# Two transformer layers: gated linear attention, differential attention, mixtures of experts

A Trainium2 kernel in raw Bass, and a series of changes to it. Each change is traced through the code, then its result is given.

The kernel keeps five instruction lists, pe, dve, act, pool and sp, in `Queues`. Every op carries a list of earlier ops to wait for, and an op that something waits for is marked, so that it increments its engine's semaphore or, for a DMA, one of a rotating set. The first phase walks eight token tiles in a software pipeline, running the `a` stages of tile t between the `b` stages of tile t - 1, with PSUM banks handed around by `take` and `give` and buffer reuse guarded by the lists in `f`. Later phases route tokens through experts, gather the sorted results back by indirect DMA into the YG slots, build split-precision queries and keys in DRAM, and run attention over four rotating QS and KS buffers before the last expert layer.

## The inputs

The reference program's inputs, by name, type and shape:

~~~text
L0_attn_x: float32 [4, 1024, 256]
L0_attn_Wq: float32 [256, 256]
L0_attn_Wk: float32 [256, 256]
L0_attn_Wv: float32 [256, 512]
L0_attn_Wg: float32 [256, 512]
L0_attn_Wgk1: float32 [256, 16]
L0_attn_Wgk2: float32 [16, 256]
L0_attn_bgk2: float32 [256]
L0_attn_Wo: float32 [512, 256]
L0_attn_rms_w: float32 [128]
L0_ffn_ln_gamma: float32 [256]
L0_ffn_ln_beta: float32 [256]
L0_ffn_router_w: float32 [8, 256]
L0_ffn_gate_up_w: float32 [8, 1536, 256]
L0_ffn_down_w: float32 [8, 256, 768]
L0_ffn_shared_gate_up_w: float32 [512, 256]
L0_ffn_shared_down_w: float32 [256, 256]
L1_attn_Wq: float32 [512, 256]
L1_attn_bq: float32 [512]
L1_attn_Wk: float32 [512, 256]
L1_attn_bk: float32 [512]
L1_attn_Wv: float32 [256, 256]
L1_attn_bv: float32 [256]
L1_attn_Wo: float32 [256, 256]
L1_attn_bo: float32 [256]
L1_attn_head_norm_w: float32 [16, 16]
L1_attn_lq1: float32 [16, 16]
L1_attn_lk1: float32 [16, 16]
L1_attn_lq2: float32 [16, 16]
L1_attn_lk2: float32 [16, 16]
L1_ffn_Wr: float32 [256, 8]
L1_ffn_Wi: float32 [8, 256, 256]
L1_ffn_Wo: float32 [8, 256, 256]
~~~

## The kernel

This version passes the check below. Parts that the changes do not touch are left out, as marked.

~~~python
from contextlib import ExitStack
import numpy as np
import concourse.bass as bass
from concourse import mybir
F32 = mybir.dt.float32
BF16 = mybir.dt.bfloat16
F32R = mybir.dt.float32r
I32 = mybir.dt.int32
U32 = mybir.dt.uint32
NT = 71
ALU = mybir.AluOpType
ACT = mybir.ActivationFunctionType
AX = mybir.AxisListType.X
class Op:
    def __init__(self, eng, fn, waits, step=1):
        self.eng, self.fn, self.waits, self.step = eng, fn, waits, step
        self.sem, self.value, self.marked = None, 0, False
def flat(x):
    out = []
    for y in x:
        if isinstance(y, (list, tuple)):
            out += flat(y)
# ... lines 23 to 25 left out
class Queues:
    ENGINES = ("pe", "dve", "act", "pool", "sp")
    def __init__(self, nc, ctx, ndma):
        self.q = {e: [] for e in self.ENGINES}
        self.sem = {e: ctx.enter_context(nc.semaphore(f"done_{e}")) for e in self.ENGINES}
        self.dsem = [ctx.enter_context(nc.semaphore(f"dma{i}")) for i in range(ndma)]
        self.dlast = [None] * ndma
        self.n = 0
        self.isem = [ctx.enter_context(nc.semaphore(f"idma{i}")) for i in range(64)]
# ... lines 35 to 43 left out
    def dma(self, eng, out, in_, *waits):
        k = self.n % len(self.dsem)
        self.n += 1
        waits = flat(waits) + ([self.dlast[k]] if self.dlast[k] else [])
        op = Op(eng, lambda e: e.dma_start(out, in_), waits, 16)
        op.sem, op.marked = self.dsem[k], True
        op.value = 16 + (self.dlast[k].value if self.dlast[k] else 0)
        for w in waits:
            w.marked = True
        self.dlast[k] = op
        self.q[eng].append(op)
        return op
    def idma(self, out, out_off, in_, in_off, *waits):
        k = self.ni % len(self.isem)
        self.ni += 1
        waits = flat(waits) + ([self.ilast[k]] if self.ilast[k] else [])
        op = Op("pool", lambda e: e.indirect_dma_start(out, out_off, in_, in_off), waits, 16)
        op.sem, op.marked = self.isem[k], True
        op.value = 16 + (self.ilast[k].value if self.ilast[k] else 0)
# ... lines 63 to 74 left out
    def barrier(self):
        end = self.last()
        for e in self.ENGINES:
            self.q[e].append(Op(e, None, [o for o in end]))
        for o in end:
            o.marked = True
    def emit(self, nc, ctx):
# ... lines 82 to 89 left out
        for name in self.ENGINES:
            ops = self.q[name]
            def body(e, ops=ops):
                seen = {}
                for o in ops:
# ... lines 95 to 99 left out
                    if o.fn:
                        ins = o.fn(e)
                        if o.marked and o.step:
                            ins.then_inc(o.sem, o.step)
            heads[name](body)
def program(nc, A, out, stages=9, dbg=None):
    with ExitStack() as ctx:
        def sb(name, shape, dt=F32, c=ctx):
            return c.enter_context(nc.sbuf_tensor(name, shape, dt))
        Q = Queues(nc, ctx, 40)
        PS = ctx.enter_context(nc.psum_tensor("PS", [128, 8, 512], F32))
        def pe(fn, *w): return Q.add("pe", fn, *w)
        def dve(fn, *w): return Q.add("dve", fn, *w)
        def act(fn, *w): return Q.add("act", fn, *w)
        def pool(fn, *w): return Q.add("pool", fn, *w)
        def mm(o, l, r, start=True, stop=True, w=(), skip=False):
            return pe(lambda e: e.matmul(o, l, r, start=start, stop=stop, skip_group_check=skip), *w)
        def tr(o, i, w=()):
            n = i.shape[0]
            return pe(lambda e: e.transpose(o, i, IDN[0:n, 0:n]), *w)
        def load(name, dst, src, *w, eng="sp"):
            return Q.dma(eng, dst, src, *w)
        def split(hi, lo, src, e1, e2, *w):
            a = e1(lambda e: e.activation(hi, src, ACT.Copy) if e1 is act else e.tensor_copy(hi, src), *w)
            return [a, e2(lambda e: e.tensor_tensor(lo, src, hi.bitcast(F32), ALU.subtract), a, *w)]
        def mm3(o, lh, ll, rh, rl, start, stop, w=()):
            mm(o, lh, rh, start, False, w)
# ... lines 127 to 129 left out
        def take():
            return banks.pop(0)
        def give(k, *ops):
            banks.append((k, flat(ops)))
        IDN = sb("IDN", [128, 128])
        EPS = sb("EPS", [128, 4])
        ST = sb("ST", [128, 4, 6])
        MV = sb("MV", [128, 4, 2])
        LV = sb("LV", [128, 4])
        RS = sb("RS", [128, 4])
        IREV = sb("IREV", [128, 8])
        GT = [sb(f"GT{i}", [128, 32]) for i in range(2)]
        PI = [sb(f"PI{i}", [128, 32], U32) for i in range(2)]
        XS_D = nc.dram_tensor("xs_sorted", (128 * NT, 256), F32, kind="Internal").ap()
        YS_D = nc.dram_tensor("ys_sorted", (128 * NT, 256), F32, kind="Internal").ap()
        XR_D = nc.dram_tensor("x_resid", (128, 32, 256), F32, kind="Internal").ap()
        l_eps = Q.dma("sp", EPS[:], A["c_eps"])
        l_idn = Q.dma("sp", IDN[:], A["c_idn"])
        l_irev = Q.dma("sp", IREV[:], A["c_irev"])
        def rsqrt(dst, src, tmp, scale, epscol, *w):
            a = act(lambda e: e.activation(tmp, src, ACT.Ln, bias=EPS[:, epscol:epscol + 1], scale=scale), l_eps, *w)
            return act(lambda e: e.activation(dst, tmp, ACT.Exp, scale=-0.5), a)
        def explog():
            act(lambda e: e.preload_act_table_set("natural_log_exp_and_others")).step = 0
        ln_state = {"free": []}
        def layernorm(tiles, outs, *w):
            ops = []
            for i, t in enumerate(tiles):
                a = dve(lambda e, i=i, t=t: e.bn_stats(ST[:, i, :], t), *w, ln_state["free"])
                ops.append(a)
            for i in range(len(tiles)):
                a = dve(lambda e, i=i: e.bn_aggr(MV[:, i, :], ST[:, i, :]), ops[i])
            n = len(tiles)
            r = rsqrt(RS[:, 0:n], MV[:, 0:n, 1], LV[:, 0:n], 1.0, 0, a)
            res = []
            for i, (t, o) in enumerate(zip(tiles, outs)):
                res.append(dve(lambda e, i=i, t=t, o=o: e.tensor_scalar(
                    o, t, MV[:, i, 0:1], RS[:, i:i + 1], ALU.subtract, ALU.mult), r))
            ln_state["free"] = [res[-1]]
            return res
        cA = ExitStack()
        NALL = sb("NALL", [128, 32, 256], F32, cA)
        LGA = sb("LGA", [128, 32, 8], F32, cA)
# ... lines 173 to 176 left out
        with ExitStack() as c1:
            s1 = lambda n, s, d=F32: sb(n, s, d, c1)
            WQ, WK = s1("WQ", [128, 2, 256]), s1("WK", [128, 2, 256])
            WV, WG = s1("WV", [128, 2, 512]), s1("WG", [128, 2, 512])
            W1 = s1("W1", [128, 2, 16])
            W2 = s1("W2", [128, 256])
            WO = s1("WO", [128, 4, 256])
            RMS = s1("RMS", [128, 512])
            GAM, BET = s1("GAM", [128, 256]), s1("BET", [128, 256])
            SGU, SDN = s1("SGU", [128, 2, 512]), s1("SDN", [128, 2, 256])
            RW = s1("RW", [128, 2, 8])
            TRI = s1("TRI", [128, 128])
            MSK = s1("MSK", [128, 128], I32)
            XTS = [s1(f"XTS{i}", [128, 2, 4, 128]) for i in range(2)]
            XS = [s1(f"XS{i}", [128, 4, 256]) for i in range(2)]
            NTT = s1("NTT", [128, 2, 4, 128])
            XG = s1("XG", [128, 512])
            GA, GE, GG = s1("GA", [128, 1024]), s1("GE", [128, 1024]), s1("GG", [128, 1024])
            EP, EM = s1("EP", [128, 2, 512]), s1("EM", [128, 2, 512])
            QG = s1("QG", [128, 2, 2, 512])
            KD, KG = s1("KD", [128, 2, 512]), s1("KG", [128, 2, 512])
            KZ = s1("KZ", [128, 2, 4, 256])
            V = s1("V", [128, 4, 512])
            AT = s1("AT", [128, 16, 128])
            SG = s1("SG", [128, 4, 512])
            Y = s1("Y", [128, 4, 512])
            YT = s1("YT", [128, 16, 128])
            S = s1("S", [128, 2, 2, 4, 128])
            SQ = s1("SQ", [128, 128])
            HS = s1("HS", [128, 2, 512])
            SU = s1("SU", [128, 2, 512])
            SS, SL, SR = s1("SS", [128, 16]), s1("SL", [128, 16]), s1("SR", [128, 16])
            lx, lxs = {}, {}
            def load_xt(t, *w):
                lx[t] = Q.dma("sp", XTS[t % 2][:].rearrange("p k b s -> p (k b) s"), A["xt"][t], *w)
            def load_xs(t, *w):
                lxs[t] = Q.dma("sp", XS[t % 2][:], x_in[:, :, t, :], *w)
            l_w1 = Q.dma("sp", W1[:], A["wgk1"])
            load_xt(0)
            l_w2 = Q.dma("sp", W2[:], A["wgk2"])
            l_q = Q.dma("sp", WQ[:], A["wq0"])
            l_k = Q.dma("sp", WK[:], A["wk0"])
# ... lines 219 to 221 left out
            l_msk = Q.dma("sp", MSK[:], A["c_msk"])
            l_rms = Q.dma("sp", RMS[:], A["rms"])
            l_o = Q.dma("sp", WO[:], A["wo0"])
            load_xt(1)
            load_xs(0)
            load_xs(1)
            l_gam = Q.dma("sp", GAM[:], A["gam"])
            l_bet = Q.dma("sp", BET[:], A["bet"])
            l_rw, l_sg, l_sd = Q.dma("sp", RW[:], A["rw"]), Q.dma("sp", SGU[:], A["sgu"]), Q.dma("sp", SDN[:], A["sdn"])
            z_xg = pool(lambda e: e.memset(XG[:], 1.0))
            z_qg = pool(lambda e: e.memset(QG[:], 0.0))
            z_kz = pool(lambda e: e.memset(KZ[:], 0.0))
            z_at = pool(lambda e: e.memset(AT[:], 0.0))
            z_s = pool(lambda e: e.memset(S[:], 0.0))
            z_na = pool(lambda e: e.memset(NALL[:], 0.0))
            zx = [Q.dma("sp", XS_D[1024 * c:min(1024 * c + 1024, 128 * NT), :].rearrange("(a p) d -> p a d", p=128),
                        NALL[:, 0:min(8, NT - 8 * c), :], z_na) for c in range((NT + 7) // 8)]
            f = {k: [] for k in "xg ga ge gg ep em qg kd kg kz v at sg y yt sr ntt hs su".split()}
            s_ready = [z_s] * 8
            s_read = [[] for _ in range(8)]
            xts_read = {}
            G = {}
            def a1(t):
                XTt = XTS[t % 2]
                xt = [XTt[:, k] for k in range(2)]
                bt = lambda k: PS[:, k, :].rearrange("p (b s) -> p b s", b=4)
                g_ = G[t] = {}
                kb, fr = take()
                mm(PS[0:16, kb, :].rearrange("p (b s) -> p b s", b=4), W1[:, 0, :], xt[0], True, False, [fr, lx[t], l_w1])
                a = mm(PS[0:16, kb, :].rearrange("p (b s) -> p b s", b=4), W1[:, 1, :], xt[1], False, True)
                xg = act(lambda e, kb=kb: e.activation(XG[0:16, :], PS[0:16, kb, :], ACT.Copy), a, z_xg, f["xg"])
                give(kb, xg)
                qk = []
                for W, l in ((WQ, l_q), (WK, l_k)):
                    for h in range(2):
                        kb, fr = take()
                        mm(bt(kb), W[:, 0, 128 * h:128 * h + 128], xt[0], True, False, [fr, l])
                        qk.append((kb, mm(bt(kb), W[:, 1, 128 * h:128 * h + 128], xt[1], False, True)))
                g2 = []
                explog()
                for p in range(2):
                    kb, fr = take()
                    for j in range(2):
                        b = 2 * p + j
                        a = mm(PS[:, kb, 256 * j:256 * j + 256], XG[:, 128 * b:128 * b + 128], W2[:],
                               True, True, [fr, xg, l_w2])
                    f["xg"] = [a]
                    c0 = 512 * p
                    z1 = act(lambda e, kb=kb, c0=c0: e.activation(GA[:, c0:c0 + 512], PS[:, kb, :], ACT.Abs), a, f["ga"])
                    z2 = act(lambda e, c0=c0: e.activation(GE[:, c0:c0 + 512], GA[:, c0:c0 + 512], ACT.Exp, scale=-1.0), z1, f["ge"])
                    z3 = act(lambda e, c0=c0: e.activation(GA[:, c0:c0 + 512], GE[:, c0:c0 + 512], ACT.Ln, bias=EPS[:, 2:3]), z2, l_eps)
                    z4 = dve(lambda e, kb=kb, c0=c0: e.scalar_tensor_tensor(
                        out=GG[:, c0:c0 + 512], in0=PS[:, kb, :], scalar=0.0, in1=GA[:, c0:c0 + 512],
                        op0=ALU.min, op1=ALU.subtract), z3, f["gg"])
                    give(kb, z4)
                    g2.append(z4)
                f["ga"], f["ge"] = g2, [z3]
                g_.update(qk=qk, g2=g2)
            def a1v(t):
                xt = [XTS[t % 2][:, k] for k in range(2)]
                vr = []
                for b in range(4):
                    kb, fr = take()
                    mm(PS[:, kb, :], xt[0][:, b, :], WV[:, 0, :], True, False, [fr, l_v])
                    a = mm(PS[:, kb, :], xt[1][:, b, :], WV[:, 1, :], False, True)
                    a = act(lambda e, kb=kb, b=b: e.activation(V[:, b, :], PS[:, kb, :], ACT.Copy), a, f["v"])
                    give(kb, a)
                    vr.append(a)
                G[t]["vr"] = vr
            def a1g(t):
                XTt = XTS[t % 2]
                sgr = []
                for b in range(4):
                    kb, fr = take()
                    mm(PS[:, kb, :], XTt[:, 0, b, :], WG[:, 0, :], True, False, [fr, l_g])
                    a = mm(PS[:, kb, :], XTt[:, 1, b, :], WG[:, 1, :], False, True)
                    xts_read[t] = [a]
                    a = act(lambda e, kb=kb, b=b: e.activation(SG[:, b, :], PS[:, kb, :], ACT.Silu), a, f["sg"])
                    give(kb, a)
                    a = pool(lambda e, b=b: e.tensor_tensor(SG[:, b, :], SG[:, b, :], RMS[:], ALU.mult), a, l_rms)
                    sgr.append(a)
                explog()
                if t + 2 < 8:
                    load_xt(t + 2, xts_read[t])
                G[t]["sgr"] = sgr
            def a2(t):
                g_ = G[t]
                qk, g2 = g_["qk"], g_["g2"]
                qgr, kdr, kgr = [], [], []
                for h in range(2):
                    kb, fr = take()
                    for b in range(4):
                        a = mm(PS[:, kb, 128 * b:128 * b + 128], GG[:, 256 * b + 128 * h:256 * b + 128 * h + 128], TRI[:],
                               True, True, [fr, g2, l_tri])
                    e1 = act(lambda e, kb=kb, h=h: e.activation(EP[:, h, :], PS[:, kb, :], ACT.Exp), a, f["ep"])
                    e2 = act(lambda e, kb=kb, h=h: e.activation(EM[:, h, :], PS[:, kb, :], ACT.Exp, scale=-1.0), a, f["em"])
                    give(kb, e2)
                    f["gg"] = [a]
                    kq, mq = qk[h]
                    for hh in range(2):
                        r = slice(64 * hh, 64 * hh + 64)
                        a = dve(lambda e, r=r, h=h, hh=hh, kq=kq: e.scalar_tensor_tensor(
                            out=QG[r, h, hh, :], in0=PS[r, kq, :], scalar=0.125, in1=EP[r, h, :],
                            op0=ALU.mult, op1=ALU.mult), e1, mq, z_qg, f["qg"])
                    give(kq, a)
                    qgr.append(a)
                    kk, mk = qk[2 + h]
                    a = dve(lambda e, h=h, kk=kk: e.tensor_tensor(KD[:, h, :], PS[:, kk, :], EM[:, h, :], ALU.mult), e2, mk, f["kd"])
                    give(kk, a)
                    kdr.append(a)
                    lastc = EP[:, h, :].rearrange("p (c s) -> p c s", s=64)[:, :, 63:64].to_broadcast([128, 8, 64])
                    a = pool(lambda e, h=h, lastc=lastc: e.tensor_tensor(
                        KG[:, h, :].rearrange("p (c s) -> p c s", s=64), KD[:, h, :].rearrange("p (c s) -> p c s", s=64),
                        lastc, ALU.mult), a, e1, f["kg"])
                    kgr.append(a)
                f["em"] = kdr
                g_.update(qgr=qgr, kdr=kdr, kgr=kgr)
            def a3(t):
# ... lines 340 to 372 left out
                    kzr.append(a2_)
                f["kg"] = [a]
                g_.update(atr=atr, kzr=kzr)
            def a4(t, between):
                g_ = G[t]
                atr, kzr, kgr, vr, sgr = (g_[k] for k in ("atr", "kzr", "kgr", "vr", "sgr"))
                ob = []
                for b in range(4):
                    kb, fr = take()
                    for hd in range(4):
                        a = mm(PS[:, kb, 128 * hd:128 * hd + 128], AT[:, 4 * b + hd, :], V[:, b, 128 * hd:128 * hd + 128],
                               hd == 0, False, [fr, atr, vr], skip=True)
                    ob.append(kb)
                f["at"] = [a]
                sk = {}
                oend = [None] * 4
                for c in range(2):
                    if c == 1:
                        between()
                    cur, nxt = c, 1 - c
                    for h in range(2):
                        kb, fr = take()
# ... lines 395 to 441 left out
            def b1(t):
                g_ = G[t]
                yr = g_["yr"]
                ytr = []
                for b in range(4):
                    kb, fr = take()
                    for hd in range(4):
                        a = tr(PS[:, kb, 128 * hd:128 * hd + 128], Y[:, b, 128 * hd:128 * hd + 128], [fr, yr[b]])
                    a2_ = act(lambda e, b=b, kb=kb: e.activation(YT[:, 4 * b:4 * b + 4, :], PS[:, kb, :].rearrange("p (h s) -> p h s", h=4), ACT.Copy), a, f["yt"])
                    give(kb, a2_)
                    ytr.append(a2_)
                f["y"] = [a]
                g_["ytr"] = ytr
            def b2(t):
                g_ = G[t]
                ytr = g_["ytr"]
                xs_t = XS[t % 2]
                res = []
                for p in range(2):
                    kb, fr = take()
                    for j in range(2):
                        b = 2 * p + j
                        for hd in range(4):
                            a = mm(PS[:, kb, 256 * j:256 * j + 256], YT[:, 4 * b + hd, :], WO[:, hd, :], hd == 0, hd == 3,
                                   [fr, ytr[b], l_o])
                    a2_ = dve(lambda e, p=p, kb=kb: e.tensor_tensor(
                        xs_t[:, 2 * p:2 * p + 2, :], xs_t[:, 2 * p:2 * p + 2, :],
                        PS[:, kb, :].rearrange("p (b d) -> p b d", b=2), ALU.add), a, lxs[t])
                    give(kb, a2_)
                    res.append(a2_)
                f["yt"] = [a]
                xs = [xs_t[:, b, :] for b in range(4)]
                n1 = layernorm(xs, xs, res)
                n2 = layernorm(xs, [nav[:, b, t, :] for b in range(4)], n1, zx)
                a = pool(lambda e: e.tensor_tensor(nav[:, :, t, :], nav[:, :, t, :], GAM[:].unsqueeze(1).to_broadcast([128, 4, 256]), ALU.mult), n2, l_gam)
                a = pool(lambda e: e.tensor_tensor(nav[:, :, t, :], nav[:, :, t, :], BET[:].unsqueeze(1).to_broadcast([128, 4, 256]), ALU.add), a, l_bet)
                g_.update(n1=n1, nr=a)
            def b3(t):
                g_ = G[t]
                ntr = []
                for k in range(2):
                    kb, fr = take()
                    for b in range(4):
                        a = tr(PS[:, kb, 128 * b:128 * b + 128], nav[:, b, t, 128 * k:128 * k + 128], [fr, g_["nr"]])
                    a = dve(lambda e, k=k, kb=kb: e.tensor_copy(NTT[:, k], PS[:, kb, :].rearrange("p (b s) -> p b s", b=4)), a, f["ntt"])
                    give(kb, a)
                    ntr.append(a)
                g_["ntr"] = ntr
            def b4(t):
                g_ = G[t]
                ntr = g_["ntr"]
                kb, fr = take()
                for b in range(4):
                    mm(PS[:, kb, 8 * b:8 * b + 8], NTT[:, 0, b, :], RW[:, 0, :], True, False, [fr, ntr, l_rw])
                    a = mm(PS[:, kb, 8 * b:8 * b + 8], NTT[:, 1, b, :], RW[:, 1, :], False, True)
                a = dve(lambda e, kb=kb: e.tensor_copy(lgv[:, :, t, :], PS[:, kb, 0:32].rearrange("p (b e) -> p b e", b=4)), a)
                give(kb, a)
                hr = []
                for fx in range(2):
                    ks = []
                    for o in range(2):
                        kb, fr = take()
                        c0 = 256 * o + 128 * fx
                        mm(PS[:, kb, :].rearrange("p (b s) -> p b s", b=4), SGU[:, 0, c0:c0 + 128], NTT[:, 0], True, False, [fr, l_sg])
                        ks.append((kb, mm(PS[:, kb, :].rearrange("p (b s) -> p b s", b=4), SGU[:, 1, c0:c0 + 128], NTT[:, 1], False, True)))
                    (kg, mg), (ku, mu) = ks
                    a1_ = act(lambda e, kg=kg, fx=fx: e.activation(SU[:, fx, :], PS[:, kg, :], ACT.Silu), mg, f["su"])
                    give(kg, a1_)
                    a2_ = dve(lambda e, ku=ku, fx=fx: e.tensor_tensor(HS[:, fx, :], PS[:, ku, :], SU[:, fx, :], ALU.mult), mu, a1_, f["hs"])
                    give(ku, a2_)
                    hr.append(a2_)
                explog()
                f["ntt"], f["su"] = [mu], [a2_]
                g_["hr"] = hr
            def b5(t):
                g_ = G[t]
                xs_t = XS[t % 2]
                for p in range(2):
                    kb, fr = take()
                    for j in range(2):
                        b = 2 * p + j
                        for fx in range(2):
                            a = mm(PS[:, kb, 256 * j:256 * j + 256], HS[:, fx, 128 * b:128 * b + 128], SDN[:, fx, :], fx == 0, fx == 1,
                                   [fr, g_["hr"], l_sd])
                    a2_ = dve(lambda e, p=p, kb=kb: e.tensor_tensor(
                        xs_t[:, 2 * p:2 * p + 2, :], xs_t[:, 2 * p:2 * p + 2, :],
                        PS[:, kb, :].rearrange("p (b d) -> p b d", b=2), ALU.add), a, g_["n1"], g_["nr"])
                    give(kb, a2_)
                f["hs"] = [a]
                st = Q.dma("sp", x_out[:, :, t, :], xs_t[:], a2_)
                if t + 2 < 8:
                    load_xs(t + 2, st)
            for t in range(9):
                now, before = t < 8, t > 0
                if now:
                    a1(t)
                if before:
                    b1(t - 1)
                if now:
                    a2(t)
                    a1v(t)
                if before:
                    b2(t - 1)
                if now:
                    a3(t)
                    a1g(t)
                if before:
                    b3(t - 1)
                if now:
                    a4(t, lambda: b4(t - 1) if t > 0 else None)
                else:
                    b4(t - 1)
                if before:
                    b5(t - 1)
            Q.barrier()
        def finish():
            o = Q.dma("sp", out, X[:], Q.last())
            Q.q["sp"].append(Op("sp", None, [o]))
            if dbg is not None:
                dd = Q.dma("sp", dbg, XT[:], Q.last())
                Q.q["sp"].append(Op("sp", None, [dd]))
            Q.emit(nc, ctx)
        if stages < 2:
            return finish()
        def choose(lg, tag, c, *w):
            b3 = [128, 32, 8]
            LG, PB, OH, T8 = (sb(n + tag, b3, F32, c) for n in ("LG", "PB", "OH", "T8"))
            M1, M2, R1 = (sb(n + tag, [128, 32], F32, c) for n in ("M1", "M2", "R1"))
            up = lambda m: m.unsqueeze(2).to_broadcast(b3)
            a = red(M1[:], lg, ALU.max, *w)
            a = tt(LG[:], lg, up(M1[:]), ALU.subtract, a)
            lg_read = a
            a = act(lambda e: e.activation(PB[:], LG[:], ACT.Exp), a)
            a = red(M2[:], PB[:], ALU.add, a)
            a = dve(lambda e: e.reciprocal(R1[:], M2[:]), a)
            a = tt(PB[:], PB[:], up(R1[:]), ALU.mult, a)
            def top(m, oh, r, a):
                a = red(m[:], PB[:], ALU.max, a)
                a = tt(T8[:], PB[:], up(m[:]), ALU.is_equal, a)
                a = tt(T8[:], T8[:], IREV[:].unsqueeze(1).to_broadcast(b3), ALU.mult, a, l_irev)
                a = red(r[:], T8[:], ALU.max, a)
                return tt(oh[:], T8[:], up(r[:]), ALU.is_equal, a)
            a = top(M1, OH, R1, a)
            a = dve(lambda e: e.scalar_tensor_tensor(out=PB[:], in0=OH[:], scalar=-2.0, in1=PB[:], op0=ALU.mult, op1=ALU.add), a)
            a = top(M2, LG, R1, a)
            return OH, LG, M1, M2, R1, T8, lg_read, a
        tt = lambda o, x, y, op, *w: dve(lambda e: e.tensor_tensor(o, x, y, op), *w)
        red = lambda o, x, op, *w: dve(lambda e: e.tensor_reduce(o, x, AX, op), *w)
        with ExitStack() as c2:
            s2 = lambda n, s, d=F32: sb(n, s, d, c2)
            WALL = s2("WALL", [128, 8 * 4608])
            SLT, ONE = s2("SLT", [128, 128]), s2("ONE", [128, 128])
            CNT = s2("CNT", [128, 104])
            INC = s2("INC", [128, 32, 8])
            TL, IT, BT_ = (s2(n, [128, 8]) for n in ("TL", "IT", "BT_"))
            TE = s2("TE", [128, 72])
            TI = s2("TI", [128, 72], I32)
            PF = s2("PF", [128, 32])
            XI = [s2(f"XI{i}", [128, 256]) for i in range(3)]
            XIT = [s2(f"XIT{i}", [128, 2, 128]) for i in range(2)]
            SI = s2("SI", [128, 768])
            HI = s2("HI", [128, 768])
            HT = s2("HT", [128, 6, 128])
            t8 = lambda m: m.rearrange("p (t e) -> p t e", e=8)
            CC, TOT = t8(SI[:, 0:256]), t8(SI[:, 256:512])
            C32 = SI[:, 512:768].rearrange("p (e t) -> p e t", t=32)
            CT = t8(HI[:, 0:576])
            POS = t8(HT[:].rearrange("p i s -> p (i s)")[:, 0:256])
            YI = [s2(f"YI{i}", [128, 256]) for i in range(2)]
            l_slt, l_cnt = Q.dma("sp", SLT[:], A["c_slt"]), Q.dma("sp", CNT[:], A["c_cnt"])
            l_we = [Q.dma("sp", WALL[:, 4608 * e_:4608 * e_ + 4608], A["we"][e_]) for e_ in range(8)]
            z_one = pool(lambda e: e.memset(ONE[:], 1.0))
            explog()
            OH1, OH2, M1, M2, R1, T8, _, a = choose(LGA[:], "a", c2)
            g_ = tt(R1[:], M2[:], M1[:], ALU.subtract, a)
            g_ = act(lambda e: e.activation(R1[:], R1[:], ACT.Exp), g_)
# ... lines 618 to 671 left out
            def wide(s, off, n):
                return lambda: WALL[:, bass.ds(regs["r"][s % 2] + off, n)]
            def mmr(o, l, get, start, stop, w=()):
                return pe(lambda e: e.matmul(o, l, get(), start=start, stop=stop), *w)
            def expert_of(s):
# ... lines 677 to 734 left out
        PARTS = nc.dram_tensor("parts", (2, 3, 512, 4096), BF16, kind="Internal").ap()
        X = sb("X", [128, 32, 256])
        VP_D = nc.dram_tensor("values", (4, 128, 8, 288), F32, kind="Internal").ap()
        with ExitStack() as c3:
            s3 = lambda n, s, d=F32: sb(n, s, d, c3)
            XH, XO = s3("XH", [128, 2, 4096], F32R), s3("XO", [128, 2, 4096], F32R)
            XL = [s3(f"XL{i}", [128, 4, 256]) for i in range(2)]
            YG = [s3(f"YG{i}", [128, 256]) for i in range(12)]
            ygf = [[] for _ in range(12)]
            xlf = [[], []]
            xtr = {}
            tt = lambda o, x, y, op, *w: dve(lambda e: e.tensor_tensor(o, x, y, op), *w)
            def combine(gI, i):
                xl = XL[gI % 2]
                if i == 0:
                    lxl[gI] = Q.dma("sp", xl[:], XR_D[:, 4 * gI:4 * gI + 4, :], xlf[gI % 2])
                if i < 4:
                    t = 4 * gI + i
                    a = []
                    for k in range(2):
                        z = (2 * t + k) % len(YG)
                        g = gathered.pop(0)
                        src = xl[:, i, :] if k == 0 else X[:, t, :]
                        a = dve(lambda e, t=t, k=k, z=z, src=src: e.scalar_tensor_tensor(
                            out=X[:, t, :], in0=YG[z][:], scalar=GT[k][:, t:t + 1], in1=src, op0=ALU.mult, op1=ALU.add),
                            g, lxl[gI], a)
                        ygf[z] = [a]
                    last_x[0] = a
                    return
                xlf[gI % 2] = [last_x[0]]
                xs = [X[:, 4 * gI + i, :] for i in range(4)]
                n1 = layernorm(xs, xs, last_x[0])
                def turn_x():
                    xr_ = []
                    for k in range(2):
                        kb, fr = take()
                        for i in range(4):
                            a = tr(PS[:, kb, 128 * i:128 * i + 128], xs[i][:, 128 * k:128 * k + 128], [fr, n1])
                        c_ = slice(512 * gI, 512 * gI + 512)
                        h = split(XH[:, k, c_], XO[:, k, c_], PS[:, kb, :], act, dve, a)
                        give(kb, h)
                        xr_ += h
                    xtr[gI] = xr_
                return turn_x
            def gather(t):
                for k in range(2):
                    z = (2 * t + k) % len(YG)
                    gathered.append(Q.idma(YG[z][:], None, YS_D, bass.IndirectOffsetOnAxis(PI[k][:, t:t + 1], 0), ygf[z]))
            gathered, lxl, last_x = [], {}, [None]
            WW = s3("WW", [128, 2, 1024])
            WWH = [s3(f"WWH{i}", [128, 2, 1024], F32R) for i in range(2)]
            WWL = [s3(f"WWL{i}", [128, 2, 1024], F32R) for i in range(2)]
            WV1, BV = s3("WV1", [128, 2, 256]), s3("BV", [128, 256])
            WVH, WVL = s3("WVH", [128, 2, 256], F32R), s3("WVL", [128, 2, 256], F32R)
            VS = s3("VS", [128, 4, 288])
            BB = s3("BB", [128, 2, 2, 4])
            CS = s3("CS", [128, 2, 1024])
            NP = 4
            T1 = [s3(f"TA{i}", [128, 512]) for i in range(NP)]
            T2 = [s3(f"TB{i}", [128, 512]) for i in range(NP)]
            PP = [s3(f"PP{i}", [128, 3, 512], BF16) for i in range(NP)]
            for t in range(6):
                gather(t)
            explog()
            l_v1, l_bv = Q.dma("sp", WV1[:], A["wv1"]), Q.dma("sp", BV[:], A["bv"])
            l_bb, l_cs = Q.dma("sp", BB[:], A["bqk"]), Q.dma("sp", CS[:], A["c_cs"])
            r_ww = []
            for i in range(2):
                l_ww = Q.dma("sp", WW[:], A["wqk"][i], r_ww)
                r_ww.append(split(WWH[i][:], WWL[i][:], WW[:], act, dve, l_ww))
            r_wv = split(WVH[:], WVL[:], WV1[:], act, dve, l_v1)
            z_vs = dve(lambda e: e.memset(VS[:], 1.0))
            tf, pf, vsf = [[] for _ in range(NP)], [[] for _ in range(NP)], [z_vs]
            def rotate(i, b, qi, fb, hf):
# ... lines 809 to 811 left out
                for bank, fx, o in ((ka, fa, 0), (kb, fr, 512)):
                    c = slice(o + 128 * fb, o + 128 * fb + 128)
                    for k in range(2):
                        a = mm3(PS[:, bank, :], WWH[qi][:, k, c], WWL[qi][:, k, c], XH[:, k, ts], XO[:, k, ts],
                                k == 0, k == 1, [fx, r_ww[qi], xtr[2 * b + hf]])
                    if o == 0:
                        am = a
# ... lines 819 to 826 left out
                give(kb, a2)
                r = pool(lambda e: e.tensor_tensor(t1[:], t1[:], t2[:], ALU.add), a1, a2)
                def first():
                    h = act(lambda e: e.activation(pp[:, 0, :], t1[:], ACT.Copy), r, pf[i % NP])
                    return dve(lambda e: e.tensor_tensor(t1[:], t1[:], pp[:, 0, :], ALU.subtract), h)
                def second(d):
                    m = act(lambda e: e.activation(pp[:, 1, :], t1[:], ACT.Copy), d)
                    l = pool(lambda e: e.tensor_tensor(pp[:, 2, :], t1[:], pp[:, 1, :], ALU.subtract), m)
                    tf[i % NP] = [l]
                    w = Q.dma("sp", PARTS[qi, :, 128 * fb:128 * fb + 128, tok:tok + 512].rearrange("c p s -> p c s"), pp[:], l)
# ... lines 837 to 857 left out
            def feeder():
                for gI in range(8):
                    for i in range(4):
                        t = 4 * gI + i
                        if t + 6 < 32:
                            yield lambda t=t, gI=gI, i=i: (combine(gI, i), gather(t + 6))
                        else:
                            yield lambda gI=gI, i=i: combine(gI, i)
                    box = []
                    yield lambda gI=gI, box=box: box.append(combine(gI, 4))
                    yield lambda box=box: box[0]()
            feed = list(feeder())
            for _ in range(12):
                feed.pop(0)()
            i, ends = 0, []
            for b in range(4):
                for qi in range(2):
                    for fb in range(4):
                        for hf in range(2):
                            ends.append([rotate(i, b, qi, fb, hf), None])
                            if i > 0:
                                ends[i - 1][1] = ends[i - 1][0][0]()
# ... lines 880 to 890 left out
        with ExitStack() as c4:
            s4 = lambda n, s, d=F32: sb(n, s, d, c4)
            QS = [s4(f"QS{i}", [128, 4, 1024], BF16) for i in range(4)]
            KS = [s4(f"KS{i}", [128, 4, 1024], BF16) for i in range(4)]
            VP = [s4(f"VP{i}", [128, 8, 288]) for i in range(2)]
            NE_ = 3
            NACC = 1
            E = s4("E", [128, NE_, 4, 512])
            IDB = s4("IDB", [128, 128], BF16)
            MR = s4("MR", [128, 128], BF16)
            WO1 = s4("WO1", [128, 2, 256])
            BO, HN = s4("BO", [128, 256]), s4("HN", [128, 256])
            L1, L2, NL = s4("L1", [128, 16]), s4("L2", [128, 16]), s4("NL", [128, 16])
            NM = [s4(f"NM{i}", [128, 4, 8]) for i in range(2)]
            MP = [s4(f"MP{i}", [32, 3, 128], BF16) for i in range(2)]
            MT = s4("MT", [32, 128])
            OT = s4("OT", [128, 1024])
            OA = [s4("OA", [128, 8, 256])] * 2
            OB = s4("OB", [128, 8, 256])
            RC = s4("RC", [128, 8, 4])
            O1, O2 = s4("O1", [128, 8, 2, 16]), s4("O2", [128, 8, 2, 16])
            MS, ML = s4("MS", [128, 128]), s4("ML", [128, 128])
            LQ = OB[:].rearrange("p i d -> p (i d)").rearrange("p (a d) -> p a d", d=256)
            explog()
            l_m = Q.dma("sp", E[:, 0, 0, 0:128], A["c_mrc"])
            l_idb = act(lambda e: e.activation(IDB[:], IDN[:], ACT.Copy))
            l_mr = act(lambda e: e.activation(MR[:], E[:, 0, 0, 0:128], ACT.Copy), l_m)
            l_o1 = Q.dma("sp", WO1[:], A["wo1"])
            l_bo, l_hn = (Q.dma("sp", d[:], A[n]) for d, n in ((BO, "bo"), (HN, "hn")))
            l_lq = Q.dma("sp", LQ[:, 0:4, :], A["lam"])
            z_k = [(pool if i % 2 else dve)(lambda e, i=i: e.memset(KS[i][96:128], 1.0)) for i in range(4)]
            li = 0.8 - 0.6 * 1.0
            a = dve(lambda e: e.tensor_tensor(LQ[:, 0, :], LQ[:, 0, :], LQ[:, 1, :], ALU.mult), l_lq)
            a2 = dve(lambda e: e.tensor_tensor(LQ[:, 2, :], LQ[:, 2, :], LQ[:, 3, :], ALU.mult), l_lq)
# ... lines 925 to 929 left out
            nl = dve(lambda e: e.scalar_tensor_tensor(out=NL[:], in0=L2[:], scalar=-li, in1=L1[:], op0=ALU.add, op1=ALU.subtract), a)
            hn = dve(lambda e: e.tensor_scalar(HN[:], HN[:], 1.0 - li, None, ALU.mult), l_hn)
            kvread = {}
            fl, ml, vr = {}, {}, {}
            turn = {"n": 0, "free": [[], []]}
            SB = [4, 5, 6] if NACC == 1 else [4, 5]
# ... lines 936 to 944 left out
            def fetch(v):
                b, g = v // 8, v % 8
                ops = []
                for qi, D in ((0, QS[v % 4]), (1, KS[v % 4])):
                    for r0, n, kp in ((0, 3, 0), (48, 2, 1), (80, 1, 2)):
                        for c in range(n):
                            src = PARTS[qi, c if qi == 0 else kp, 64 * g:64 * g + 64, 1024 * b:1024 * b + 1024]
                            ops.append(Q.dma("sp", D[r0 + 16 * c:r0 + 16 * c + 16, :, :],
                                             src.rearrange("(j r) s -> r j s", r=16), kvread.get(v - 4)))
                fl[v] = ops
            nmfree, mpfree, otfree, rcfree = [[], []], [[], []], [[], []], []
            efree = [[] for _ in range(NE_)]
            cnt = {"e": 0, "pend": None}
            vread, oread = {}, [[], []]
            mtfree = []
            def load_values(b):
                vr[b] = [Q.dma("sp", VP[b % 2][:], VP_D[b], vread.get(b - 2))]
            def maxima(v):
                Qs, Ks, nm = QS[v % 4], KS[v % 4], NM[v % 2]
                jobs = [(i, (2 * p, 2 * p + 1)) for i in range(4) for p in range(2)]
                jobs += [(i, (j,)) for i in range(4, 8) for j in range(4)]
                def step(i, js):
                    k, fr = pair()
                    W = 128 * (i + 1)
                    for n_, j in enumerate(js):
                        lhs = Qs[0:96, j, 128 * i:128 * i + 128]
                        for p in range((W + 511) // 512):
                            n = min(512, W - 512 * p)
                            bank = 2 * k + (n_ if len(js) == 2 else p)
                            a = mm(PS[:, bank, 0:n], lhs, Ks[0:96, j, 512 * p:512 * p + n], True, True, [fr, fl[v]])
                            if 512 * p + n == W:
                                a = mm(PS[:, bank, n - 128:n], IDB[:], MR[:], False, True, [l_idb, l_mr], skip=True)
                    if len(js) == 2:
                        src, dst = pv(k)[:, :, 0:W], nm[:, js[0]:js[0] + 2, i]
                    else:
                        src, dst = pv(k).rearrange("p k s -> p (k s)")[:, 0:W], nm[:, js[0], i:i + 1]
                    a = dve(lambda e: e.tensor_reduce(dst, src, AX, ALU.max), a, nmfree[v % 2])
                    turn["free"][k] = [a]
# ... lines 983 to 999 left out
            def exponentials(v):
# ... lines 1001 to 1003 left out
                for p in range(2):
                    for kt in range(4 * p + 4):
# ... lines 1006 to 1008 left out
                        for pr in range(2):
                            def step(p=p, kt=kt, q0=q0, n=n, pr=pr, st=st):
                                if pr == 0:
                                    st["e"] = cnt["e"] % NE_
# ... lines 1013 to 1092 left out
            def project(b, a, bo, ob_read):
                oa = OA[b % 2]
                OTT = OB[:].rearrange("p i d -> p (i d)").rearrange("p (k s) -> p k s", k=2)
# ... lines 1096 to 1153 left out
        with ExitStack() as c5:
            s5 = lambda n, s, d=F32: sb(n, s, d, c5)
            RW2 = s5("RW2", [128, 2, 8])
            COMB = s5("COMB", [128, 32, 8])
            WI = s5("WI", [128, 8, 2, 256])
            WO2 = s5("WO2", [128, 8, 2, 256])
            CH, CL = s5("CH", [128, 2, 8, 256], F32R), s5("CL", [128, 2, 8, 256], F32R)
            XF = [s5(f"XF{i}", [128, 2, 512]) for i in range(2)]
            ZH, ZL = s5("ZH", [128, 2, 4096], F32R), s5("ZL", [128, 2, 4096], F32R)
            YO = [s5(f"YO{i}", [128, 4, 256]) for i in range(2)]
# ... lines 1164 to 1233 left out
def layout(inputs):
# ... lines 1235 to 1245 left out
    a["rms"] = bc(np.tile(f("L0_attn_rms_w"), 4))
# ... lines 1247 to 1253 left out
    a["c_eps"] = np.tile(np.array([1e-5, 1e-6, 1.0, 0.0], np.float32), (128, 1))
    a["c_irev"] = np.tile(np.arange(8, 0, -1).astype(np.float32), (128, 1))
# ... lines 1256 to 1260 left out
    a["c_cnt"] = np.tile(np.concatenate([128.0 * np.arange(32), np.arange(72)]).astype(np.float32), (128, 1))
# ... lines 1262 to 1284 left out
def kernel(**inputs):
# ... lines 1286 to 1289 left out
    aps = {k: nc.dram_tensor("in_" + k, v.shape, mybir.dt.from_np(v.dtype), kind="ExternalInput").ap() for k, v in a.items()}
    out = nc.dram_tensor("out_0_dram", (128, 32, 256), F32, kind="ExternalOutput").ap()
# ... lines 1292 to 1296 left out
~~~

## The check

Each version is built for the chip and then run in the instruction-level simulator with its race detector on. The run must end, and the outputs must be finite and agree with the reference within bounds. A version can fail by a data race (a PSUM bank conflict among them), a semaphore race, a deadlock, NaN or inf, wrong values, a read of memory that it has not written, or a refusal by the build. The simulator fills memory that was never written with NaN and refuses most reads of bytes that still belong to an earlier tile.

## Change 1, to the kernel above

~~~diff
--- before.py
+++ after.py
@@ -739,8 +739,8 @@
             s3 = lambda n, s, d=F32: sb(n, s, d, c3)
             XH, XO = s3("XH", [128, 2, 4096], F32R), s3("XO", [128, 2, 4096], F32R)
             XL = [s3(f"XL{i}", [128, 4, 256]) for i in range(2)]
-            YG = [s3(f"YG{i}", [128, 256]) for i in range(12)]
-            ygf = [[] for _ in range(12)]
+            YG = [s3(f"YG{i}", [128, 256]) for i in range(6)]
+            ygf = [[] for _ in range(6)]
             xlf = [[], []]
             xtr = {}
             tt = lambda o, x, y, op, *w: dve(lambda e: e.tensor_tensor(o, x, y, op), *w)
~~~

The change cuts the YG buffers, and the ygf lists that guard them, from twelve to six, and leaves the gathers six tiles ahead of combine. Two things are to be checked: whether every gather into a YG slot waits, through ygf, for the combine that reads that slot's earlier rows, and whether each op popped from gathered filled the slot z that combine then reads.

With six slots, `z = (2 * t + k) % len(YG)` gives tile 0 the slots YG0 and YG1, and tile 3 the same two. The loop `for t in range(6):` queues twelve gathers before any `combine`, so `ygf[0]` is still empty when tile 3 is gathered. The other wait, `self.ilast[k]`, names the last user of the op's own semaphore; twelve consecutive calls take twelve different ones of 64, so it is not tile 0's gather. The Trainium skill, "DMA: Bandwidth & Descriptors", says that two DMAs on one queue are not ordered in their writes. Nothing orders the two writes of YG0.

`gathered` starts with twelve ops; each tile pops two, and `gather(t + 6)` appends two. So `combine` of tile t pops the gathers of tile t, which did target its z. That wait does not protect the contents: tile 3's gather waits for no `combine`, so YG0 can hold tile 3's rows when tile 0 reads it. The opening gathers already form a data race.

Verdict: it fails with a data race.

Result: the version failed with a data race.

~~~text
RaceCondition: Single-core race (core 0)
WRITE(YG0) without proper synchronization with prior op WRITE(YG0) that updates idma0 to 32, but this WRITE only waited on idma0 >= 16. Both are SDMA packets (numbered per (queue, engine) ring, over the whole run, in the order their producers registered them): prior is packets on SWDGE queue 0 (qPoolDynamic) engines 0,1,2,3,4,5,6,7,8,9,10,11,12,13,14,15 (#64 on engine 0); current is packets on SWDGE queue 0 (qPoolDynamic) engines 0,1,2,3,4,5,6,7,8,9,10,11,12,13,14,15 (#70 on engine 0): same ring (engine 0), but no packet from #64 up to (not including) #70 carries DMB or WB, and a bit on the la [cut]
[cut]
~~~

## Change 2, to the kernel above

~~~diff
--- before.py
+++ after.py
@@ -918,7 +918,7 @@
             l_o1 = Q.dma("sp", WO1[:], A["wo1"])
             l_bo, l_hn = (Q.dma("sp", d[:], A[n]) for d, n in ((BO, "bo"), (HN, "hn")))
             l_lq = Q.dma("sp", LQ[:, 0:4, :], A["lam"])
-            z_k = [(pool if i % 2 else dve)(lambda e, i=i: e.memset(KS[i][96:128], 1.0)) for i in range(4)]
+            z_k = [dve(lambda e, i=i: e.memset(KS[i][96:128], 1.0)) for i in range(4)]
             li = 0.8 - 0.6 * 1.0
             a = dve(lambda e: e.tensor_tensor(LQ[:, 0, :], LQ[:, 0, :], LQ[:, 1, :], ALU.mult), l_lq)
             a2 = dve(lambda e: e.tensor_tensor(LQ[:, 2, :], LQ[:, 2, :], LQ[:, 3, :], ALU.mult), l_lq)
@@ -950,7 +950,7 @@
                         for c in range(n):
                             src = PARTS[qi, c if qi == 0 else kp, 64 * g:64 * g + 64, 1024 * b:1024 * b + 1024]
                             ops.append(Q.dma("sp", D[r0 + 16 * c:r0 + 16 * c + 16, :, :],
-                                             src.rearrange("(j r) s -> r j s", r=16), kvread.get(v - 4)))
+                                             src.rearrange("(j r) s -> r j s", r=16), kvread.get(v - 4), z_k))
                 fl[v] = ops
             nmfree, mpfree, otfree, rcfree = [[], []], [[], []], [[], []], []
             efree = [[] for _ in range(NE_)]
~~~

The change puts all four memsets of KS rows 96 to 127 on dve and makes every fetch DMA wait for z_k. Two things are to be checked: whether every matmul that reads KS[96:128] is ordered after the memset of that buffer, and whether no memset in z_k depends on a fetch that now waits for it.

Each op in `z_k` fills `KS[i][96:128]` for one i. `fetch(v)` issues six row blocks (3 + 2 + 1) for QS and six for KS, and each of the twelve DMAs now lists `z_k`, which `flat` unpacks into all four memsets. The ops become `fl[v]`, which the matmuls in `maxima` wait for. A matmul that reads KS rows 96 to 127 together with rows 0 to 95 needs the rows that `fetch` writes, so the order that brings it the fetched rows brings it the memset too. Any wait that names `z_k` still holds the same four ops, whichever queue they stand on. The diff adds waits and takes none away.

The memsets are queued with no wait argument, above the definition of `fetch`. Ops ahead of them on dve were made before any fetch, so none can wait for one. The chain runs one way: memset on dve, DMA on sp, matmul on pe. `fetch` writes rows 0 to 95 only, so it never overwrites the ones. No circle and no unordered pair arises.

Verdict: it passes the check.

Result: the version passed the check.

## Change 3, on top of change 2

~~~diff
--- before.py
+++ after.py
@@ -207,12 +207,11 @@
             SU = s1("SU", [128, 2, 512])
             SS, SL, SR = s1("SS", [128, 16]), s1("SL", [128, 16]), s1("SR", [128, 16])
             lx, lxs = {}, {}
-            def load_xt(t, *w):
+            def load_x(t, *w):
                 lx[t] = Q.dma("sp", XTS[t % 2][:].rearrange("p k b s -> p (k b) s"), A["xt"][t], *w)
-            def load_xs(t, *w):
                 lxs[t] = Q.dma("sp", XS[t % 2][:], x_in[:, :, t, :], *w)
             l_w1 = Q.dma("sp", W1[:], A["wgk1"])
-            load_xt(0)
+            load_x(0)
             l_w2 = Q.dma("sp", W2[:], A["wgk2"])
             l_q = Q.dma("sp", WQ[:], A["wq0"])
             l_k = Q.dma("sp", WK[:], A["wk0"])
@@ -222,9 +221,7 @@
             l_msk = Q.dma("sp", MSK[:], A["c_msk"])
             l_rms = Q.dma("sp", RMS[:], A["rms"])
             l_o = Q.dma("sp", WO[:], A["wo0"])
-            load_xt(1)
-            load_xs(0)
-            load_xs(1)
+            load_x(1)
             l_gam = Q.dma("sp", GAM[:], A["gam"])
             l_bet = Q.dma("sp", BET[:], A["bet"])
             l_rw, l_sg, l_sd = Q.dma("sp", RW[:], A["rw"]), Q.dma("sp", SGU[:], A["sgu"]), Q.dma("sp", SDN[:], A["sdn"])
@@ -301,8 +298,6 @@
                     a = pool(lambda e, b=b: e.tensor_tensor(SG[:, b, :], SG[:, b, :], RMS[:], ALU.mult), a, l_rms)
                     sgr.append(a)
                 explog()
-                if t + 2 < 8:
-                    load_xt(t + 2, xts_read[t])
                 G[t]["sgr"] = sgr
             def a2(t):
                 g_ = G[t]
@@ -530,7 +525,7 @@
                 f["hs"] = [a]
                 st = Q.dma("sp", x_out[:, :, t, :], xs_t[:], a2_)
                 if t + 2 < 8:
-                    load_xs(t + 2, st)
+                    load_x(t + 2, st, xts_read[t])
             for t in range(9):
                 now, before = t < 8, t > 0
                 if now:
@@ -739,8 +734,8 @@
             s3 = lambda n, s, d=F32: sb(n, s, d, c3)
             XH, XO = s3("XH", [128, 2, 4096], F32R), s3("XO", [128, 2, 4096], F32R)
             XL = [s3(f"XL{i}", [128, 4, 256]) for i in range(2)]
-            YG = [s3(f"YG{i}", [128, 256]) for i in range(12)]
-            ygf = [[] for _ in range(12)]
+            YG = [s3(f"YG{i}", [128, 256]) for i in range(6)]
+            ygf = [[] for _ in range(6)]
             xlf = [[], []]
             xtr = {}
             tt = lambda o, x, y, op, *w: dve(lambda e: e.tensor_tensor(o, x, y, op), *w)
@@ -781,7 +776,7 @@
                     z = (2 * t + k) % len(YG)
                     gathered.append(Q.idma(YG[z][:], None, YS_D, bass.IndirectOffsetOnAxis(PI[k][:, t:t + 1], 0), ygf[z]))
             gathered, lxl, last_x = [], {}, [None]
-            WW = s3("WW", [128, 2, 1024])
+            WW = [s3(f"WW{i}", [128, 2, 1024]) for i in range(2)]
             WWH = [s3(f"WWH{i}", [128, 2, 1024], F32R) for i in range(2)]
             WWL = [s3(f"WWL{i}", [128, 2, 1024], F32R) for i in range(2)]
             WV1, BV = s3("WV1", [128, 2, 256]), s3("BV", [128, 256])
@@ -793,15 +788,13 @@
             T1 = [s3(f"TA{i}", [128, 512]) for i in range(NP)]
             T2 = [s3(f"TB{i}", [128, 512]) for i in range(NP)]
             PP = [s3(f"PP{i}", [128, 3, 512], BF16) for i in range(NP)]
-            for t in range(6):
+            for t in range(3):
                 gather(t)
             explog()
+            l_ww = [Q.dma("sp", WW[i][:], A["wqk"][i]) for i in range(2)]
             l_v1, l_bv = Q.dma("sp", WV1[:], A["wv1"]), Q.dma("sp", BV[:], A["bv"])
             l_bb, l_cs = Q.dma("sp", BB[:], A["bqk"]), Q.dma("sp", CS[:], A["c_cs"])
-            r_ww = []
-            for i in range(2):
-                l_ww = Q.dma("sp", WW[:], A["wqk"][i], r_ww)
-                r_ww.append(split(WWH[i][:], WWL[i][:], WW[:], act, dve, l_ww))
+            r_ww = [split(WWH[i][:], WWL[i][:], WW[i][:], act, dve, l_ww[i]) for i in range(2)]
             r_wv = split(WVH[:], WVL[:], WV1[:], act, dve, l_v1)
             z_vs = dve(lambda e: e.memset(VS[:], 1.0))
             tf, pf, vsf = [[] for _ in range(NP)], [[] for _ in range(NP)], [z_vs]
@@ -859,8 +852,8 @@
                 for gI in range(8):
                     for i in range(4):
                         t = 4 * gI + i
-                        if t + 6 < 32:
-                            yield lambda t=t, gI=gI, i=i: (combine(gI, i), gather(t + 6))
+                        if t + 3 < 32:
+                            yield lambda t=t, gI=gI, i=i: (combine(gI, i), gather(t + 3))
                         else:
                             yield lambda gI=gI, i=i: combine(gI, i)
                     box = []
~~~

The change merges the XTS and XS loads into load_x, halves YG with gathers three tiles ahead, and gives WW two buffers. Two things are to be checked: whether each gather into a YG slot is queued after the combine that records its last read in ygf, and whether load_x refills XTS and XS only after the last reads of their old contents.

The opening loop gathers tiles 0 to 2 into YG0 to YG5, each slot once. After that `gather(t + 3)` uses z = (2t + 6 + k) % 6 = (2t + k) % 6, the slots that `combine` of tile t reads. In `(combine(gI, i), gather(t + 3))` the combine is called first and sets `ygf[z] = [a]`, which the gather passes to `Q.idma`. `gathered` starts with six ops, with two popped per tile and two appended while t + 3 < 32, so each tile pops its own gathers, and tiles 3 to 31 are gathered once each.

`load_x(t + 2, st, xts_read[t])` stands in `b5(t)`. `st` is the store that reads XS last, behind the add `a2_`, which waits for `g_["nr"]` and so for both layernorms. `xts_read[t]` is the last matmul of `a1g(t)`; in the lines printed, XTS is read on pe only, by `a1`, `a1v` and `a1g`, and MATMULs complete in program order, so it covers them all. `b5(t)` runs in trip t + 1, before `a1(t + 2)` waits for `lx[t + 2]`. Each WW[i] is loaded once, and its `split` waits for `l_ww[i]`. The second WW takes 8 KiB more per partition and the halved YG gives back 6; the buffers printed for this phase, with X and the constants, then come to about 207 KiB, just within the roughly 208 usable.

Verdict: it passes the check.

Result: the version passed the check.

## Change 4, to the kernel above

~~~diff
--- before.py
+++ after.py
@@ -859,8 +859,8 @@
                 for gI in range(8):
                     for i in range(4):
                         t = 4 * gI + i
-                        if t + 6 < 32:
-                            yield lambda t=t, gI=gI, i=i: (combine(gI, i), gather(t + 6))
+                        if t + 3 < 32:
+                            yield lambda t=t, gI=gI, i=i: (combine(gI, i), gather(t + 3))
                         else:
                             yield lambda gI=gI, i=i: combine(gI, i)
                     box = []
~~~

The change makes feeder gather tile t + 3 instead of t + 6, with twelve YG buffers and the six opening gathers kept. Two things are to be checked: whether gathered.pop(0) hands combine the gather that filled the YG slot for its own tile, and whether each gather into a slot is ordered against that slot's reader through ygf.

The opening loop gathers tiles 0 to 5, twelve ops into YG0 to YG11. The feeder then pairs `combine` of tile t with `gather(t + 3)`, so `gathered` runs through tiles 0, 1, 2, 3, 4, 5, 3, 4, 5, 6 and on. Tiles 0 to 5 pop their own gathers. Tile 6 reads YG0 and YG1 but pops the second gathers of tile 3, which wrote YG6 and YG7; nothing makes it wait for its own. That is one fault.

The other comes earlier in the program. After `combine(0, 0)`, `gather(3)` uses z = 6 and 7. `ygf[6]` is still empty, since tile 3's `combine` is the first to set it, and `self.ilast[k]` belongs to another of the 64 semaphores than the opening gather of YG6. DMAs on one queue are not ordered in their writes, so two writes of YG6 race, before tile 6 is reached. Both copy the same rows through column 3 of `PI[0]`, so on a chip this pair alone leaves the right values; tile 6 is where stale rows can be read.

Verdict: it fails with a data race.

Result: the version failed with a data race.

~~~text
RaceCondition: Single-core race (core 0)
WRITE(YG6) without proper synchronization with prior op WRITE(YG6) that updates idma6 to 32, but this WRITE only waited on idma6 >= 16. Both are SDMA packets (numbered per (queue, engine) ring, over the whole run, in the order their producers registered them): prior is packets on SWDGE queue 0 (qPoolDynamic) engines 0,1,2,3,4,5,6,7,8,9,10,11,12,13,14,15 (#70 on engine 0); current is packets on SWDGE queue 0 (qPoolDynamic) engines 0,1,2,3,4,5,6,7,8,9,10,11,12,13,14,15 (#76 on engine 0): same ring (engine 0), but no packet from #70 up to (not including) #76 carries DMB or WB, and a bit on the la [cut]
[cut]
~~~

## Change 5, on top of change 3

~~~diff
--- before.py
+++ after.py
@@ -149,8 +149,6 @@
         def rsqrt(dst, src, tmp, scale, epscol, *w):
             a = act(lambda e: e.activation(tmp, src, ACT.Ln, bias=EPS[:, epscol:epscol + 1], scale=scale), l_eps, *w)
             return act(lambda e: e.activation(dst, tmp, ACT.Exp, scale=-0.5), a)
-        def explog():
-            act(lambda e: e.preload_act_table_set("natural_log_exp_and_others")).step = 0
         ln_state = {"free": []}
         def layernorm(tiles, outs, *w):
             ops = []
@@ -238,6 +236,8 @@
             s_read = [[] for _ in range(8)]
             xts_read = {}
             G = {}
+            def explog():
+                act(lambda e: e.preload_act_table_set("natural_log_exp_and_others"))
             def a1(t):
                 XTt = XTS[t % 2]
                 xt = [XTt[:, k] for k in range(2)]
@@ -273,9 +273,6 @@
                     give(kb, z4)
                     g2.append(z4)
                 f["ga"], f["ge"] = g2, [z3]
-                g_.update(qk=qk, g2=g2)
-            def a1v(t):
-                xt = [XTS[t % 2][:, k] for k in range(2)]
                 vr = []
                 for b in range(4):
                     kb, fr = take()
@@ -284,7 +281,7 @@
                     a = act(lambda e, kb=kb, b=b: e.activation(V[:, b, :], PS[:, kb, :], ACT.Copy), a, f["v"])
                     give(kb, a)
                     vr.append(a)
-                G[t]["vr"] = vr
+                g_.update(qk=qk, g2=g2, vr=vr)
             def a1g(t):
                 XTt = XTS[t % 2]
                 sgr = []
@@ -297,7 +294,6 @@
                     give(kb, a)
                     a = pool(lambda e, b=b: e.tensor_tensor(SG[:, b, :], SG[:, b, :], RMS[:], ALU.mult), a, l_rms)
                     sgr.append(a)
-                explog()
                 G[t]["sgr"] = sgr
             def a2(t):
                 g_ = G[t]
@@ -368,7 +364,7 @@
                     kzr.append(a2_)
                 f["kg"] = [a]
                 g_.update(atr=atr, kzr=kzr)
-            def a4(t, between):
+            def a4(t):
                 g_ = G[t]
                 atr, kzr, kgr, vr, sgr = (g_[k] for k in ("atr", "kzr", "kgr", "vr", "sgr"))
                 ob = []
@@ -382,8 +378,6 @@
                 sk = {}
                 oend = [None] * 4
                 for c in range(2):
-                    if c == 1:
-                        between()
                     cur, nxt = c, 1 - c
                     for h in range(2):
                         kb, fr = take()
@@ -505,7 +499,6 @@
                     a2_ = dve(lambda e, ku=ku, fx=fx: e.tensor_tensor(HS[:, fx, :], PS[:, ku, :], SU[:, fx, :], ALU.mult), mu, a1_, f["hs"])
                     give(ku, a2_)
                     hr.append(a2_)
-                explog()
                 f["ntt"], f["su"] = [mu], [a2_]
                 g_["hr"] = hr
             def b5(t):
@@ -527,26 +520,23 @@
                 if t + 2 < 8:
                     load_x(t + 2, st, xts_read[t])
             for t in range(9):
-                now, before = t < 8, t > 0
-                if now:
+                if t < 8:
                     a1(t)
-                if before:
+                if t > 0:
                     b1(t - 1)
-                if now:
+                if t < 8:
                     a2(t)
-                    a1v(t)
-                if before:
+                    a1g(t)
+                if t > 0:
                     b2(t - 1)
-                if now:
+                if t < 8:
                     a3(t)
-                    a1g(t)
-                if before:
+                if t > 0:
                     b3(t - 1)
-                if now:
-                    a4(t, lambda: b4(t - 1) if t > 0 else None)
-                else:
+                if t < 8:
+                    a4(t)
+                if t > 0:
                     b4(t - 1)
-                if before:
                     b5(t - 1)
             Q.barrier()
         def finish():
@@ -606,7 +596,6 @@
             l_slt, l_cnt = Q.dma("sp", SLT[:], A["c_slt"]), Q.dma("sp", CNT[:], A["c_cnt"])
             l_we = [Q.dma("sp", WALL[:, 4608 * e_:4608 * e_ + 4608], A["we"][e_]) for e_ in range(8)]
             z_one = pool(lambda e: e.memset(ONE[:], 1.0))
-            explog()
             OH1, OH2, M1, M2, R1, T8, _, a = choose(LGA[:], "a", c2)
             g_ = tt(R1[:], M2[:], M1[:], ALU.subtract, a)
             g_ = act(lambda e: e.activation(R1[:], R1[:], ACT.Exp), g_)
@@ -790,7 +779,6 @@
             PP = [s3(f"PP{i}", [128, 3, 512], BF16) for i in range(NP)]
             for t in range(3):
                 gather(t)
-            explog()
             l_ww = [Q.dma("sp", WW[i][:], A["wqk"][i]) for i in range(2)]
             l_v1, l_bv = Q.dma("sp", WV1[:], A["wv1"]), Q.dma("sp", BV[:], A["bv"])
             l_bb, l_cs = Q.dma("sp", BB[:], A["bqk"]), Q.dma("sp", CS[:], A["c_cs"])
@@ -904,7 +892,6 @@
             O1, O2 = s4("O1", [128, 8, 2, 16]), s4("O2", [128, 8, 2, 16])
             MS, ML = s4("MS", [128, 128]), s4("ML", [128, 128])
             LQ = OB[:].rearrange("p i d -> p (i d)").rearrange("p (a d) -> p a d", d=256)
-            explog()
             l_m = Q.dma("sp", E[:, 0, 0, 0:128], A["c_mrc"])
             l_idb = act(lambda e: e.activation(IDB[:], IDN[:], ACT.Copy))
             l_mr = act(lambda e: e.activation(MR[:], E[:, 0, 0, 0:128], ACT.Copy), l_m)
~~~

The change folds a1v into a1, moves a1g before b2 and b4 after a4, and keeps only a1's explog call, without a step of 0. Two things are to be checked: whether the order of take and give leaves every PSUM bank free before its next writer, and whether act evaluates Exp and Ln correctly after Silu without the removed preloads.

PS has eight banks. `take` returns a bank with the ops that last read it, the stage passes them as `fr` to its matmuls, and `give` appends the bank with its new reader; this does not depend on the order of stages. `a1` holds four banks in `qk`, while its gate and V loops and `b1` take and give one at a time, which makes five. `a2` gives back `kq` and `kk` for both h, so `a1g` starts without them. `b4`, which holds two in `ks`, ran while `a4` held four in `ob`; it now follows `a4`. Between the old and new place of the V writes stand only `b1` and `a2`, and neither touches `f["v"]`. `a4` unpacks `vr` and `sgr`, and it still follows both writes.

`explog` returns nothing and activations follow it in `a1`, so its op is never waited for nor last on act at the barrier. It stays unmarked and issues no increment. For Exp and Ln after Silu, the Trainium skill, "ScalarE: Activation LUTs", says that a back-end pass puts a table load before every activation that needs one. So the removed preloads are not needed for Exp and Ln to be evaluated correctly.

Verdict: it passes the check.

Result: the version passed the check.

## Change 6, on top of change 3

~~~diff
--- before.py
+++ after.py
@@ -149,8 +149,6 @@
         def rsqrt(dst, src, tmp, scale, epscol, *w):
             a = act(lambda e: e.activation(tmp, src, ACT.Ln, bias=EPS[:, epscol:epscol + 1], scale=scale), l_eps, *w)
             return act(lambda e: e.activation(dst, tmp, ACT.Exp, scale=-0.5), a)
-        def explog():
-            act(lambda e: e.preload_act_table_set("natural_log_exp_and_others")).step = 0
         ln_state = {"free": []}
         def layernorm(tiles, outs, *w):
             ops = []
@@ -238,6 +236,8 @@
             s_read = [[] for _ in range(8)]
             xts_read = {}
             G = {}
+            def explog():
+                act(lambda e: e.preload_act_table_set("natural_log_exp_and_others"))
             def a1(t):
                 XTt = XTS[t % 2]
                 xt = [XTt[:, k] for k in range(2)]
~~~

The change moves the definition of explog into the first phase's block and drops its step of 0, leaving every call in place. Two things are to be checked: whether the preload that ends b4, if Q.barrier marks it, increments done_act as the waiters expect, and whether every call of explog runs after its new definition and within its scope.

`b4` calls `explog()` after its two Silu activations, and `b5` queues nothing on act. In trip t = 8 no `a` stage runs, so the preload of `b4(7)` is the last op on act when `Q.barrier()` marks the last ops. The new definition leaves its step at 1, and `ins.then_inc(o.sem, o.step)` gives it an increment of done_act. If Silu fx 0 brings done_act to v, Silu fx 1 brings v + 1 and the preload v + 2.

The `HS` product of fx 0 waits on dve for v. ACTIVATEs stream through one pipeline in FIFO order, so fx 1 cannot count before fx 0. The preload is not one of these ACTIVATEs and has no waits, so nothing orders its increment behind that wait. Landing at v - 1, it lets dve read `SU[:, 0, :]` too early: a semaphore race.

The second place holds. A `with` block opens no scope in Python, so `explog` is a local of `program`, and `a1(0)`, its first caller, runs after the definition.

Verdict: it fails with a semaphore race.

Result: the version failed with a semaphore race.

~~~text
SemaphoreRace: Activation (I-27736) increments semaphore 102:done_act from 392 to 393 and is not ordered after DVE (I-22163)'s wait for it >= 391, which can be met by Activation (I-27733) (incremented it to 391) and also by this update: on hardware the wait may pass after either.
~~~
